# A change to a kernel

A Trainium2 kernel in raw Bass for eight cores. Each change is traced through the code before it is run; then its result is given, and at the end why.

## The inputs

From the reference program:

~~~python
kernel_name = 'mk_adj_resnorm_d1_adj_r2_a68433'
_drawn_inputs = setup_inputs
def setup_inputs(seed: int=0):
    np.random.seed(seed)
    _w = jnp.asarray
    def _rec_inputs():
        import jax
        import jax.numpy as jnp
        _gk = jax.random.key(seed)
        x = 7.22e-05 + 1 * jax.random.normal(jax.random.fold_in(_gk, 1), (3327, 512), jnp.float32)
        _w = (1.0 + jnp.arange(3327, dtype=jnp.float32)) ** (-0.5)
        _w = _w / _w.mean()
        _pij = jnp.clip(0.00480914 * _w[:, None] * _w[None, :], 0.0, 1.0)
        _a = jax.random.uniform(jax.random.fold_in(_gk, 2), (3327, 3327)) < _pij
        adj = _a.astype(jnp.int32)
        return (x, adj)
    x, adj = _rec_inputs()
    def _L0_gnn_setup():
        import jax, jax.numpy as jnp
        import numpy as np
        N, D, O = (4096, 512, 512)
        key = jax.random.key(seed)
        ks = jax.random.split(key, 6)
        s = 1.0 / np.sqrt(D)
        x = jax.random.normal(ks[0], (N, D), dtype=jnp.float32)
        adj = jax.random.randint(ks[1], (N, N), 0, 2, dtype=jnp.int32)
        Wf = jax.random.normal(ks[2], (D, D), dtype=jnp.float32) * s
        Wg = jax.random.normal(ks[3], (D, D), dtype=jnp.float32) * s
        W = jax.random.normal(ks[4], (D, O), dtype=jnp.float32) * s
        bf = jnp.zeros((D,), dtype=jnp.float32)
        bg = jnp.zeros((D,), dtype=jnp.float32)
        bW = jnp.zeros((O,), dtype=jnp.float32)
        return {'x': x, 'adj': adj, 'Wf': Wf, 'bf': bf, 'Wg': Wg, 'bg': bg, 'W': W, 'bW': bW}
    _L0_gnn_all = _L0_gnn_setup()
    _L0_gnn_in = {k: v for k, v in _L0_gnn_all.items() if k in ('Wf', 'bf', 'Wg', 'bg', 'W', 'bW')}
    del _L0_gnn_all
    return {'x': x, 'adj': adj, 'L0_gnn_Wf': _L0_gnn_in['Wf'], 'L0_gnn_bf': _L0_gnn_in['bf'], 'L0_gnn_Wg': _L0_gnn_in['Wg'], 'L0_gnn_bg': _L0_gnn_in['bg'], 'L0_gnn_W': _L0_gnn_in['W'], 'L0_gnn_bW': _L0_gnn_in['bW']}
def setup_inputs(seed=0):
    import zlib
    import numpy as np
    out = dict(_drawn_inputs(seed))
    spreads = {'L0_gnn_bf': (0.0, 0.1), 'L0_gnn_bg': (0.0, 0.46), 'L0_gnn_bW': (0.0, 0.1)}
    factors = {}
    for name, (base, spread) in spreads.items():
        noise = np.random.default_rng([zlib.crc32(name.encode()), seed]).standard_normal(out[name].shape)
        drawn = base * np.exp(spread * noise) if base else spread * noise
        out[name] = jnp.asarray(drawn.astype(out[name].dtype))
    for name, factor in factors.items():
        out[name] = (out[name] * factor).astype(out[name].dtype)
    return out
~~~

## The kernel

This version passes the check below. Parts that the changes do not touch are left out, as marked.

~~~python
from contextlib import ExitStack
import concourse.bass as bass
from concourse import mybir
ALU = mybir.AluOpType
ACT = mybir.ActivationFunctionType
AX = mybir.AxisListType
F32 = mybir.dt.float32
F16 = mybir.dt.float16
BF16 = mybir.dt.bfloat16
I32 = mybir.dt.int32
RED_MAX = bass.bass_isa.ReduceOp.max
NCORES = 8
P = 128
EPS = 1e-5
TOP = 14
PSCALE = float(2 ** TOP)
MASKED = float(2.0 ** 126)
PAD_BIAS = -1e30
LEAST_MAX = float(2.0 ** -30)
EXPONENT_BITS = 0x7F800000
HALF_BIAS = float(127 << 22)
SCALE_BITS = float((TOP + 2 * 127) << 23)
def gnn_kernel(nc, xq, xT, x_nat, adjT, x_rows, Wf, bf_cols, WgT, bg_cols, W, bW, out):
    KC, NQ = xq.shape[1:]
    T, D = x_nat.shape[1:]
    HQ = NQ // 2
    QT = HQ // 2
    ROWS = [min(P, NQ - i * P) for i in range(-(-NQ // P))]
    NR = len(ROWS)
    NPAIR = T // 2
    assert NQ == 4 * QT and NR == 4 and ROWS[-1] < P and T % 2 == 0 and KC * P == D
    SUM_GROWTH = 2.0 ** -12
    assert T * P < 2 ** 12
# ... lines 34 to 39 stand in the diff
    END_GROUPS = (4, 2, 2)
    END_TILES = sum(END_GROUPS)
    START_TILES = 12
    TAIL_TILES = 4
    Y_CUT = D // 2
    WARM_UP = 6
    HALVES = ((0, HQ), (HQ, NQ))
    FULL = (T - END_TILES) // 2
    units = [(2 * p, 2, 0, NQ) for p in range(FULL)]
# ... lines 49 to 55 left out
    soft += [(a, 2, 0, NQ) for a in range(START_TILES, T, 2)]
# ... lines 57 to 61 left out
    with ExitStack() as ctx:
        def sb(name, shape, dt):
            return ctx.enter_context(nc.sbuf_tensor(name, shape, dt))
        def sem(name):
            return ctx.enter_context(nc.semaphore(name))
# ... lines 67 to 74 stand in the diff
        att = S[:, :, :].rearrange("p t n -> p (t n)").bitcast(F16).rearrange("p (t h s n) -> p t h s n", t=T, h=2, s=2)
        adj_t = sb("adj_t", [P, ADJ_RING, 2, NQ], I32)
        sign = sb("sign", [P, SIGN_RING, 2 * NQ], BF16)
        v32 = sb("v32", [P, V_RING, 2, D], F32)
        qs = sb("qs", [P, 2, KC, NQ], F16)
        nb = sb("nb", [P, NQ], F32)
        top = sb("top", [P, 2, NQ], F32)
        total = sb("total", [P, 2, NQ], F32)
        row = sb("row", [P, NQ], F32)
        fold = sb("fold", [P, 2, HQ], F32)
        m_all = sb("m_all", [P, NQ], F32)
        ident = sb("ident", [P, P], F32)
        ones = sb("ones", [P, P], F32)
# ... lines 88 to 90 left out
        Wf_s = in_S(0, KC, D)
        WgT_s = in_S(KC * D, KC, D)
        xq_s = in_S(2 * KC * D, KC, NQ)
        f32 = in_S(2 * KC * D + KC * NQ, KC, NQ)
        fbg = in_S(2 * KC * D + 2 * KC * NQ, 1, NQ)[:, 0, :]
        xs_flat = xs[:, 0:2 * FULL, :, :].rearrange("p t s d -> p (t s d)").bitcast(F32)
        E_SIZE = 2 * NQ
        E = xs_flat[:, 0:E_RING * E_SIZE].rearrange("p (r n) -> p r n", r=E_RING)
        W_AT = E_RING * E_SIZE
        W_n = xs_flat[:, W_AT:W_AT + KC * D].rearrange("p (c d) -> p c d", c=KC)
        Ws = xs_flat[:, W_AT + KC * D:W_AT + 2 * KC * D].bitcast(F16).rearrange("p (s c d) -> p s c d", s=2, c=KC)
        Y_AT = W_AT + 2 * KC * D
        y = xs_flat[:, Y_AT:Y_AT + NR * D].rearrange("p (h d) -> p h d", h=NR)
        bWs = xs_flat[:, Y_AT + NR * D:Y_AT + (NR + 1) * D]
        u_s = qs
        Y_PARTS = [(i, 0, D, bank) for i, bank in enumerate((0, 1, 4))] + [(3, 0, Y_CUT, 5), (3, Y_CUT, D, 2)]
        bf_c = sb("bf_c", [P, KC], F32)
        bg_c = sb("bg_c", [P, KC], F32)
# ... lines 109 to 120 stand in the diff
        table_loaded = sb("table_loaded", [P, 1], F32)
        top_col = sb("top_col", [P, NQ // QT], F32)
        fin = sb("fin", [P, 6, NR], F32)
        RECIPROCAL, FACTOR, VARIANCE, RSTD, MINUS_MEAN, SHIFT = range(6)
        bn6 = sb("bn6", [P, len(Y_PARTS), 6], F32)
        bn2 = sb("bn2", [P, NR, 2], F32)
        ps = ctx.enter_context(nc.psum_tensor("ps", [P, 8, 512], F32))
        F_BANK, Q_BANK, NB_BANK = 0, 4, 0
        U_BANKS, SUM_BANK = (2, 3, 6, 7), 5
        TURN_BANK, MAX_BANK = (6, 4), (7, 5)
        f_in = [sem(f"f_in{k}") for k in range(KC)]
        wf0_in = [sem(f"wf0_in{h}") for h in range(2)]
        wg_in = [sem(f"wg_in{k}") for k in range(KC)]
        biases_in, w_in, bW_in, y_in = sem("biases_in"), sem("w_in"), sem("bW_in"), sem("y_in")
        x_in = [sem(f"x_in{n}") for n in range(NX)]
        adj_in = [sem(f"adj_in{n}") for n in range(ADJ_RING)]
        v_in = [sem(f"v_in{n}") for n in range(V_RING)]
# ... lines 138 to 147 stand in the diff
        v_scaled, v_hi, v_lo_early, v_lo = sem("v_scaled"), sem("v_hi"), sem("v_lo_early"), sem("v_lo")
        scores_done, evacuated, sign_ready, masked = (sem("scores_done"), sem("evacuated"), sem("sign_ready"),
                                                      sem("masked"))
        topped, folded, row_top, turned = sem("topped"), sem("folded"), sem("row_top"), sem("turned")
        col_ready, spread, m_ready = sem("col_ready"), sem("spread"), sem("m_ready")
        lowered, lowered_early, exp_done = sem("lowered"), sem("lowered_early"), sem("exp_done")
        att_hi, att_lo = sem("att_hi"), sem("att_lo")
        summed, row_total, sum_done, factor_ready = sem("summed"), sem("row_total"), sem("sum_done"), sem("factor_ready")
        W_hi, W_lo, u_done, u_hi, u_lo = sem("W_hi"), sem("W_lo"), sem("u_done"), sem("u_hi"), sem("u_lo")
        y_biased, y_done, y_ready = sem("y_biased"), sem("y_done"), sem("y_ready")
# ... lines 158 to 167 stand in the diff
            return len([end for end in GROUP_PAIRS if end <= pair])
        def stats_of(g):
            a, b = XGROUPS[g]
            return (X_STAT + a if g else X0_STAT), X_STAT + b
        def slot_of(u):
            a, n, lo, hi = units[u]
            bank = 2 * ((u + 1) % SLOTS)
            flat = ps[:, bank:bank + 2, :].rearrange("p b n -> p (b n)")
            return flat.rearrange("p (t n) -> p t n", t=1024 // (512 if hi - lo == NQ else 256))[:, 0:n, 0:hi - lo]
# ... lines 177 to 182 left out
        def spread_over(vec, unit):
            a, n, lo, hi = unit
            return vec[:, lo:hi].unsqueeze(1).to_broadcast([P, n, hi - lo])
# ... lines 186 to 191 left out
        def adj_slot(pair):
            return (pair - NPAIR) % ADJ_RING
# ... lines 194 to 206 left out
        def _(sp):
# ... lines 208 to 211 left out
            for k in range(KC):
                sp.dma_start(WgT_s[:, k, :], WgT[:, k, :]).then_inc(wg_in[k], 16)
# ... lines 214 to 219 left out
            for n, (a, b) in enumerate(XPIECES):
# ... lines 221 to 223 left out
                sp.dma_start(x_all[:, a:b, :], xT[:, a:b, :]).then_inc(x_in[n], 16)
# ... lines 225 to 231 left out
            for pair in range(ADJ_RING, NPAIR):
# ... lines 233 to 237 left out
            sp.dma_start(W_n, W).then_inc(w_in, 16)
            for i, n in enumerate(ROWS):
                sp.dma_start(y[0:n, i, :], x_rows[i * P:i * P + n, :]).then_inc(y_in, 16)
            sp.dma_start(bWs, bW.rearrange("(a d) -> a d", a=1).to_broadcast([P, D])).then_inc(bW_in, 16)
            for pair in range(V_RING + V_EARLY, NPAIR):
# ... lines 243 to 247 left out
        @block.gpsimd
        def _(pool):
            nc.gpsimd.memset(ident[:, :], 0.0).then_inc(ident_zeroed, 1)
            pool.wait_ge(ident_zeroed, 1)
            nc.gpsimd.affine_select(out=ident[:, :], in_=ident[:, :], compare_op=ALU.not_equal, fill=1.0, base=0,
# ... lines 253 to 287 stand in the diff
                nc.gpsimd.tensor_tensor(V[:, tiles, 1, :], v32[:, pair % V_RING, :, :], V[:, tiles, 0, :],
                                        ALU.subtract).then_inc(v_lo_early, 1)
            pool.wait_ge(m_ready, 1)
            for n in POOL_LOWERS:
                lower(nc.gpsimd, n).then_inc(lowered_early, 1)
            for n, unit in enumerate(soft):
                a, _, lo, hi = unit
                e = ring(E, n % E_RING, unit)
                pool.wait_ge(exp_done, n + 1)
                if a == 0:
                    nc.gpsimd.tensor_copy(total[:, :, lo:hi], e).then_inc(summed, 1)
                else:
                    pool.wait_ge(summed, n)
# ... lines 301 to 307 stand in the diff
                                    ALU.add).then_inc(y_biased, 1)
            short = slice(0, ROWS[-1])
            nc.gpsimd.tensor_tensor(y[short, NR - 1, :], y[short, NR - 1, :], bWs[short, :], ALU.add).then_inc(y_biased, 1)
            for i, n in enumerate(ROWS):
                pool.wait_ge(variance_ready, i + 1)
                nc.gpsimd.tensor_tensor(fin[0:n, RSTD, i:i + 1], fin[0:n, VARIANCE, i:i + 1], neg_half[0:n, :],
                                        ALU.pow).then_inc(rstd_ready, 1)
                if i < NR - 1:
                    pool.wait_ge(rstd_ready, i + 1)
                    nc.gpsimd.tensor_tensor(fin[:, SHIFT, i:i + 1], fin[:, MINUS_MEAN, i:i + 1],
                                            fin[:, RSTD, i:i + 1], ALU.mult).then_inc(shift_ready, 1)
        @block.scalar
        def _(act):
            for h in range(2):
                columns = slice(h * D // 2, (h + 1) * D // 2)
                act.dma_start(Wf_s[:, 0, columns], Wf[:, 0, columns]).then_inc(wf0_in[h], 16)
            act.dma_start(bf_c[:, :], bf_cols).then_inc(biases_in, 16)
# ... lines 325 to 328 left out
            def x_scale(pair):
                act.wait_ge(x_scaled, group_of(pair) + 1)
                tiles = slice(2 * pair, 2 * pair + 2)
                nc.scalar.activation(x_all[:, tiles, :], x_all[:, tiles, :], ACT.Copy,
                                     scale=col(sX[group_of(pair)])).then_inc(xs_scaled, 1)
            def x_high(pair):
                act.wait_ge(xs_scaled, pair + 1)
                tiles = slice(2 * pair, 2 * pair + 2)
                nc.scalar.copy(xs[:, tiles, 0, :], x_all[:, tiles, :]).then_inc(xs_hi, 1)
            def x_split(pair):
                x_scale(pair)
                x_high(pair)
            def x_bound(n):
                a, b = XPIECES[n]
                act.wait_ge(x_in[n], 16)
                first = (a - XPIECES[ACT_PIECES][0]) * D
                nc.scalar.activation(spare[:, first:first + (b - a) * D], x_all[:, a:b, :].rearrange("p t d -> p (t d)"),
                                     ACT.Square, accum_out=stats[:, X_STAT + n:X_STAT + n + 1]).then_inc(x_bounds, 1)
            def v_split(pair):
# ... lines 348 to 351 left out
                if pair < V_EARLY:
                    nc.scalar.activation(x, x, ACT.Copy, scale=col(sV)).then_inc(v_scaled, 1)
                    act.wait_ge(v_scaled, pair + 1)
                    nc.scalar.copy(hi, x).then_inc(v_hi, 1)
                else:
                    nc.scalar.activation(hi, x, ACT.Copy, scale=col(sV)).then_inc(v_hi, 1)
# ... lines 358 to 368 left out
            def copy_max(h):
                act.wait_ge(spread, h + 1)
                lo, hi = HALVES[h]
                nc.scalar.copy(m_all[:, lo:hi], ps[:, MAX_BANK[h], 0:HQ]).then_inc(m_ready, 1)
            def f_bias(m):
# ... lines 374 to 398 stand in the diff
            for n in range(ACT_PIECES, NX):
                x_bound(n)
            act.wait_ge(x_bounds, NX - ACT_PIECES)
            next_v, next_x = 0, GROUP_PAIRS[1]
            for u in range(2, NU):
                for _ in range(2 if u in X_TWICE else 1):
                    if next_x < NPAIR:
                        x_split(next_x)
# ... lines 407 to 413 left out
            def soften(n):
# ... lines 415 to 421 left out
                if a + tiles < T:
                    last = nc.scalar.activation(e, s, ACT.Exp)
                else:
                    nc.scalar.activation(e[:, 0:tiles - 1, :], s[:, 0:tiles - 1, :], ACT.Exp)
                    last = nc.scalar.activation(e[:, tiles - 1, :], s[:, tiles - 1, :], ACT.Exp, bias=pad_bias[:, :])
                last.then_inc(exp_done, 1)
                act.wait_ge(exp_done, n + 1)
                nc.scalar.activation(weights(unit, 0), halved(e, unit), ACT.Copy, scale=PSCALE).then_inc(att_hi, 1)
# ... lines 430 to 434 left out
            for n in range(SPLIT_SOFT, NS):
                soften(n)
                if n >= V_SOFT and next_v < NPAIR:
# ... lines 438 to 440 left out
            nc.scalar.activation(Ws[:, 0, :, :], W_n, ACT.Copy, scale=col(sW)).then_inc(W_hi, 1)
            for c in range(KC):
                act.wait_ge(u_done, c + 1)
                nc.scalar.activation(u_s[:, 0, c, :], ps[:, U_BANKS[c], 0:NQ], ACT.Copy,
                                     scale=SUM_GROWTH / PSCALE).then_inc(u_hi, 1)
            for i in range(NR - 1):
                act.wait_ge(shift_ready, i + 1)
                nc.scalar.activation(y[:, i, :], y[:, i, :], ACT.Identity, bias=fin[:, SHIFT, i:i + 1],
                                     scale=fin[:, RSTD, i:i + 1]).then_inc(out_ready, 1)
        @block.vector
        def _(dve):
            links = [0]
            def link(ins):
                links[0] += 1
                ins.then_inc(prep, 1)
                dve.wait_ge(prep, links[0])
            def amax(k, src):
                return nc.vector.tensor_reduce(stats[:, k:k + 1], src, AX.X if len(src.shape) == 2 else AX.XY, ALU.max,
# ... lines 459 to 472 stand in the diff
                return amax(X_STAT + n, x_all[:, a:b, :])
            def v_low(pair):
                dve.wait_ge(v_hi, pair + 1)
                tiles = slice(2 * pair, 2 * pair + 2)
                nc.vector.scalar_tensor_tensor(V[:, tiles, 1, :], v32[:, pair % V_RING, :, :], col(sV),
# ... lines 478 to 501 stand in the diff
            for k in range(KC):
                dve.wait_ge(f_in[k], 32 if k else 16)
                amax(XQ_STAT + k, xq_s[:, k, :])
                if k == 0:
                    for h in range(2):
# ... lines 507 to 554 stand in the diff
            for k in range(1, KC):
# ... lines 556 to 564 stand in the diff
                nc.vector.scalar_tensor_tensor(tiles_of(S, unit), slot_of(u), col(kX[group_of(unit[0] // 2)]),
                                               spread_over(nb, unit), ALU.mult, ALU.max).then_inc(evacuated, 1)
            def mask(u):
                unit = units[u]
                dve.wait_ge(evacuated, u + 1)
                dve.wait_ge(sign_ready, u + 1)
                nc.vector.scalar_tensor_tensor(tiles_of(S, unit), ring(sign, u % SIGN_RING, unit), MASKED, tiles_of(S, unit),
                                               ALU.mult, ALU.min).then_inc(masked, 1)
            tops = [0]
            def raise_top(u):
                a, n, lo, hi = units[u]
                dve.wait_ge(masked, u + 1)
                for b in range(a, a + n, 2):
                    if u == 0:
                        nc.vector.tensor_copy(top[:, :, lo:hi], S[:, b:b + 2, lo:hi]).then_inc(topped, 1)
                    else:
                        dve.wait_ge(topped, tops[0])
                        nc.vector.tensor_tensor(top[:, :, lo:hi], top[:, :, lo:hi], S[:, b:b + 2, lo:hi],
                                                ALU.max).then_inc(topped, 1)
                    tops[0] += 1
# ... lines 585 to 592 left out
            def max_column(h):
                dve.wait_ge(turned, h + 1)
                nc.vector.tensor_reduce(top_col[0:QT, 2 * h:2 * h + 2],
                                        ps[0:QT, TURN_BANK[h], 0:2 * P].rearrange("p (h n) -> p h n", h=2), AX.X,
# ... lines 597 to 599 left out
            def some_v():
                if next_v[0] < NPAIR:
# ... lines 602 to 605 left out
                lower(nc.vector, n).then_inc(lowered, 1)
            def weights_low(n):
                unit = soft[n]
                dve.wait_ge(att_hi, n + 1)
                nc.vector.scalar_tensor_tensor(weights(unit, 1), halved(ring(E, n % E_RING, unit), unit), PSCALE,
# ... lines 611 to 632 stand in the diff
            lower_unit(0)
            lower_unit(1)
            lower_unit(2)
            weights_low(0)
            mask(NU - 3)
# ... lines 638 to 640 left out
            mask(NU - 2)
            raise_top(NU - 3)
            evacuate(NU - 1)
            weights_low(3)
            mask(NU - 1)
            raise_top(NU - 2)
# ... lines 647 to 652 left out
            for n in range(SPLIT_SOFT, NS):
                if n + 1 < NS:
                    lower_unit(n + 1)
                weights_low(n)
                if n >= V_SOFT:
# ... lines 658 to 665 stand in the diff
            link(nc.vector.reciprocal(col(out_unit), col(out_unit)))
            dve.wait_ge(W_hi, 1)
            nc.vector.scalar_tensor_tensor(Ws[:, 1, :, :], W_n, col(sW), Ws[:, 0, :, :], ALU.mult,
                                           ALU.subtract).then_inc(W_lo, 1)
            for c in range(KC):
                dve.wait_ge(u_hi, c + 1)
                nc.vector.scalar_tensor_tensor(u_s[:, 1, c, :], ps[:, U_BANKS[c], 0:NQ], SUM_GROWTH / PSCALE,
                                               u_s[:, 0, c, :], ALU.mult, ALU.subtract).then_inc(u_lo, 1)
            dve.wait_ge(sum_done, 1)
            for n, tiles in ((P, slice(0, NR - 1)), (ROWS[-1], slice(NR - 1, NR))):
                link(nc.vector.reciprocal(fin[0:n, RECIPROCAL, tiles], ps[0:n, SUM_BANK, tiles]))
                nc.vector.tensor_scalar(fin[0:n, FACTOR, tiles], fin[0:n, RECIPROCAL, tiles], sc[0:n, out_unit:out_unit + 1],
                                        None, ALU.mult).then_inc(factor_ready, 1)
            dve.wait_ge(y_biased, 2)
            dve.wait_ge(factor_ready, 2)
            def residual(part):
# ... lines 682 to 684 left out
                nc.vector.scalar_tensor_tensor(y[0:n, i, lo:hi], ps[0:n, bank, 0:hi - lo], fin[0:n, FACTOR, i:i + 1],
                                               y[0:n, i, lo:hi], ALU.mult, ALU.add).then_inc(y_ready, 1)
# ... lines 687 to 694 left out
            def variance(i):
                dve.wait_ge(mean_ready, i + 1)
                n = ROWS[i]
                if i < NR - 1:
                    nc.vector.tensor_scalar(fin[0:n, MINUS_MEAN, i:i + 1], bn2[0:n, i, 0:1], -1.0, None, ALU.mult)
                nc.vector.tensor_scalar(fin[0:n, VARIANCE, i:i + 1], bn2[0:n, i, 1:2], EPS, None,
                                        ALU.add).then_inc(variance_ready, 1)
# ... lines 702 to 717 left out
            nc.vector.tensor_scalar(y[0:n, LAST, :], y[0:n, LAST, :], bn2[0:n, LAST, 0:1], fin[0:n, RSTD, LAST:LAST + 1],
                                    ALU.subtract, ALU.mult).then_inc(last_out_ready, 1)
        @block.tensor
        def _(pe):
            pe.wait_ge(ones_ready, 1)
            for _ in range(WARM_UP):
                nc.tensor.matmul(ps[:, Q_BANK, 0:P], ones[:, :], ones[:, :], start=True, stop=True)
            for k, m in [(0, m) for m in range(KC)] + [(k, m) for m in range(KC) for k in range(1, KC)]:
                pe.wait_ge(f_in[k], 32 if k else 16)
                if k == 0:
                    pe.wait_ge(wf0_in[2 * m // KC], 16)
                last = nc.tensor.matmul(ps[:, F_BANK + m, 0:NQ], Wf_s[:, k, m * P:(m + 1) * P], xq_s[:, k, :],
# ... lines 730 to 746 stand in the diff
                dst = slot_of(u)
                if first == 0:
                    pe.wait_ge(xs_lo, (a + n) // 2)
                    if u >= SLOTS:
                        pe.wait_ge(evacuated, u - SLOTS + 1)
                for j in range(first, last_tile):
                    for k in range(KC):
                        x_hi, x_lo = (xs[:, a + j, s, k * P:(k + 1) * P] for s in range(2))
                        q_high, q_rest = (qs[:, s, k, lo:hi] for s in range(2))
                        if u == 0 and j == 0:
                            pe.wait_ge(q_hi, k + 1)
                        nc.tensor.matmul(dst[:, j, :], x_hi, q_high, start=(k == 0), stop=False)
                        nc.tensor.matmul(dst[:, j, :], x_lo, q_high, start=False, stop=False)
                        if u == 0 and j == 0:
                            pe.wait_ge(q_lo, k + 1)
                        last = nc.tensor.matmul(dst[:, j, :], x_hi, q_rest, start=False, stop=(k == KC - 1))
                if last_tile == n:
                    last.then_inc(scores_done, 1)
            def turn_max(h):
                pe.wait_ge(row_top, h + 1)
                for g in range(2):
                    start = HALVES[h][0] + g * QT
                    last = nc.tensor.transpose(ps[0:QT, TURN_BANK[h], g * P:(g + 1) * P], row[:, start:start + QT], ident[:, :])
                last.then_inc(turned, 1)
            def spread_max(h):
                pe.wait_ge(col_ready, h + 1)
                for g in range(2):
                    k = 2 * h + g
                    last = nc.tensor.transpose(ps[:, MAX_BANK[h], g * QT:(g + 1) * QT],
                                               top_col[0:QT, k:k + 1].to_broadcast([QT, P]), ident[0:QT, 0:QT])
                last.then_inc(spread, 1)
            def attend(t, lo, hi, n, chunks=range(KC)):
# ... lines 779 to 781 left out
                w_hi, w_lo = (att[:, t, h, s, :] for s in range(2))
                for c in chunks:
                    dst = ps[:, U_BANKS[c], lo:hi].rearrange("p (h n) -> p h n", n=HQ)
                    x_hi, x_lo = (V[:, t, s, c * P:(c + 1) * P] for s in range(2))
                    nc.tensor.matmul(dst, x_hi, w_hi, start=(t == 0 and lo == 0), stop=False)
                    nc.tensor.matmul(dst, x_hi, w_lo, start=False, stop=False)
                    last = nc.tensor.matmul(dst, x_lo, w_hi, start=False, stop=(t == T - 1))
                return last
# ... lines 790 to 804 stand in the diff
                elif u != LAST_UNIT[0] + 2:
                    scores(u)
            for t in range(START_TILES):
                attend(t, *HALVES[0], t // 2)
                if t == START_TILES - 6:
                    turn_max(1)
                if t == START_TILES - 5:
                    spread_max(1)
            for t in range(START_TILES):
                attend(t, *HALVES[1], SPLIT_SOFT + t // 2)
# ... lines 815 to 821 stand in the diff
            pe.wait_ge(row_total, 1)
            for i, n in enumerate(ROWS):
                last = nc.tensor.matmul(ps[0:n, SUM_BANK, i:i + 1], row[:, i * P:i * P + n], ones[:, 0:1],
                                        start=True, stop=True)
            last.then_inc(sum_done, 1)
            pe.wait_ge(W_lo, 1)
            for i, lo, hi, bank in Y_PARTS:
# ... lines 829 to 831 left out
                dst = ps[0:ROWS[i], bank, 0:hi - lo]
                for k in range(KC):
                    pe.wait_ge(u_lo, k + 1)
                    u_hi_k, u_lo_k = (u_s[:, s, k, rows] for s in range(2))
                    nc.tensor.matmul(dst, u_hi_k, Ws[:, 0, k, lo:hi], start=(k == 0), stop=False)
                    nc.tensor.matmul(dst, u_hi_k, Ws[:, 1, k, lo:hi], start=False, stop=False)
                    last = nc.tensor.matmul(dst, u_lo_k, Ws[:, 0, k, lo:hi], start=False, stop=(k == KC - 1))
                last.then_inc(y_done, 1)
def build_program(nc, shapes, out_shape):
    args = [nc.dram_tensor(name, shape, I32 if name == "adjT" else F32, kind="ExternalInput").ap()
# ... lines 842 to 880 left out
~~~

## The check

Each version is built for the chip and then run in the instruction-level simulator with its race detector on. The run must end, and the outputs must be finite and agree with the reference within bounds. A version can fail by a data race, a semaphore race, a deadlock, NaN or inf, wrong values, a read of memory that it has not written, or a refusal by the build. The simulator fills memory that was never written with NaN and refuses most reads of bytes that still belong to an earlier tile.

## Change 1, to the kernel above

~~~diff
--- before.py
+++ after.py
@@ -34,6 +34,10 @@
     XPIECES = [(0, 4), (4, 8), (8, 12), (12, 16), (16, 20), (20, 24), (24, T)]
     XGROUPS = [(0, 1), (1, 2), (2, 4), (4, len(XPIECES))]
     NG = len(XGROUPS)
+    JOIN_WIDTH = (4,) + (1,) * (NG + 1)
+    JOIN_BANKS = ((0, 1), (2, 3), (0, 1), (0, 1), (6, 7), (0, 1))
+    NJ = len(JOIN_WIDTH)
+    W_JOIN = NJ - 1
     GROUP_PAIRS = [XPIECES[b - 1][1] // 2 for _, b in XGROUPS]
     ACT_PIECES = 5
     ADJ_RING, SIGN_RING, V_RING, E_RING, SLOTS = 4, 3, 3, 3, 3
@@ -67,8 +71,6 @@
         xs = sb("xs", [P, T, 2, D], F16)
         V = sb("V", [P, T, 2, D], F16)
         xs_late = xs[:, T - 8:T, :, :].rearrange("p t s d -> p (t s d)")
-        Wg_s = xs_late[:, 0:2 * KC * D].rearrange("p (s c d) -> p s c d", s=2, c=KC)
-        f_s = xs_late[:, 2 * KC * D:2 * KC * (D + NQ)].rearrange("p (s c n) -> p s c n", s=2, c=KC)
         spare = xs_late.bitcast(F32)
         x_all = V[:, :, :, :].rearrange("p t s d -> p t (s d)").bitcast(F32)
         S = sb("S", [P, T, NQ], F32)
@@ -109,12 +111,11 @@
         neg_bg = sb("neg_bg", [P, KC], F32)
         NX = len(XPIECES)
         X0_STAT, X_STAT = 0, 1
-        XQ_STAT, WF_STAT, BF_STAT = (X_STAT + NX + i * KC for i in range(3))
-        WG_STAT = BF_STAT + 1
-        W_STAT = WG_STAT + KC
-        NSTAT = W_STAT + 1
+        XQ_STAT, WF_STAT, WG_STAT = (X_STAT + NX + i * KC for i in range(3))
+        NSTAT = WG_STAT + KC
         stats = sb("stats", [P, NSTAT], F32)
-        stats_all = sb("stats_all", [P, NSTAT], F32)
+        peak = sb("peak", [P, NJ, 4], F32)
+        peak_row = sb("peak_row", [4, NJ], F32)
         sc = sb("sc", [P, 32], F32)
         pad_bias = sb("pad_bias", [P, 1], F32)
         neg_half = sb("neg_half", [P, 1], F32)
@@ -138,10 +139,10 @@
         ident_zeroed, ident_ready, ones_ready, half_ready = (sem("ident_zeroed"), sem("ident_ready"),
                                                              sem("ones_ready"), sem("half_ready"))
         nbg_ready, fbg_ready, f_done, f_ready = sem("nbg_ready"), sem("fbg_ready"), sem("f_done"), sem("f_ready")
-        f_bound, f_scaled, f_hi, f_lo = sem("f_bound"), sem("f_scaled"), sem("f_hi"), sem("f_lo")
-        wg_scaled, wg_hi, wg_lo = sem("wg_scaled"), sem("wg_hi"), sem("wg_lo")
         q_done, q_hi, q_lo, nb_done, nb_ready = sem("q_done"), sem("q_hi"), sem("q_lo"), sem("nb_done"), sem("nb_ready")
-        stats_ready, stats_joined, x_bounds, prep = sem("stats_ready"), sem("stats_joined"), sem("x_bounds"), sem("prep")
+        peak_ready, peak_turned, peak_joined, peak_spread = (sem("peak_ready"), sem("peak_turned"), sem("peak_joined"),
+                                                             sem("peak_spread"))
+        x_bounds, prep = sem("x_bounds"), sem("prep")
         x_scaled, q_scaled, w_scaled = sem("x_scaled"), sem("q_scaled"), sem("w_scaled")
         v_scale_ready = sem("v_scale_ready")
         xs_scaled, xs_hi, xs_lo = sem("xs_scaled"), sem("xs_hi"), sem("xs_lo")
@@ -158,10 +159,10 @@
         bn_done, mean_ready, variance_ready = sem("bn_done"), sem("mean_ready"), sem("variance_ready")
         rstd_ready, shift_ready = sem("rstd_ready"), sem("shift_ready")
         out_ready, last_out_ready, stored = sem("out_ready"), sem("last_out_ready"), sem("stored")
-        mXq, mWf, mWg, mF, mQ, mW = range(6)
-        sWg, sF, sQ, sW, sV = range(6, 11)
-        mX, sX, kX = (range(11 + i * NG, 11 + (i + 1) * NG) for i in range(3))
-        kQ, out_unit, exponent = (11 + 3 * NG + i for i in range(3))
+        mXq, mWf, mWg, mBf, mF, mQ, mW = range(7)
+        sQ, sW, sV = range(7, 10)
+        mX, sX, kX = (range(10 + i * NG, 10 + (i + 1) * NG) for i in range(3))
+        out_unit, exponent = (10 + 3 * NG + i for i in range(2))
         def col(k):
             return sc[:, k:k + 1]
         def group_of(pair):
@@ -253,35 +254,13 @@
                                     pattern=[[-1, P]], channel_multiplier=1).then_inc(ident_ready, 1)
             nc.gpsimd.memset(neg_half[:, :], -0.5).then_inc(half_ready, 1)
             pool.wait_ge(half_ready, 1)
-            def join(n, a, b):
-                pool.wait_ge(stats_ready, n + 1)
-                nc.gpsimd.partition_all_reduce(stats_all[:, a:b], stats[:, a:b], P, RED_MAX).then_inc(stats_joined, 1)
             def x_low(pair):
                 pool.wait_ge(xs_hi, pair + 1)
                 tiles = slice(2 * pair, 2 * pair + 2)
                 nc.gpsimd.tensor_tensor(xs[:, tiles, 1, :], x_all[:, tiles, :], xs[:, tiles, 0, :],
                                         ALU.subtract).then_inc(xs_lo, 1)
-            join(0, XQ_STAT, BF_STAT + 1)
-            join(1, WG_STAT, WG_STAT + KC)
-            def wg_low(k):
-                pool.wait_ge(wg_hi, k + 1)
-                nc.gpsimd.tensor_tensor(Wg_s[:, 1, k, :], WgT_s[:, k, :], Wg_s[:, 0, k, :], ALU.subtract).then_inc(wg_lo, 1)
-            for k in range(KC - 1):
-                wg_low(k)
-            join(2, *stats_of(0))
-            wg_low(KC - 1)
-            x_low(0)
-            join(3, *stats_of(1))
-            for pair in range(1, GROUP_PAIRS[1]):
+            for pair in range(NPAIR):
                 x_low(pair)
-            for g in range(2, NG):
-                if g < NG - 1:
-                    join(g + 2, *stats_of(g))
-                for pair in range(GROUP_PAIRS[g - 1], GROUP_PAIRS[g]):
-                    x_low(pair)
-                    if pair == GROUP_PAIRS[NG - 2] - 2:
-                        pool.wait_ge(x_bounds, NX - ACT_PIECES)
-                        join(NG + 1, *stats_of(NG - 1))
             for pair in range(V_EARLY):
                 pool.wait_ge(v_hi, pair + 1)
                 tiles = slice(2 * pair, 2 * pair + 2)
@@ -301,7 +280,6 @@
                     nc.gpsimd.tensor_tensor(total[:, :, lo:hi], total[:, :, lo:hi], e, ALU.add).then_inc(summed, 1)
             pool.wait_ge(summed, NS)
             nc.gpsimd.tensor_tensor(row[:, :], total[:, 0, :], total[:, 1, :], ALU.add).then_inc(row_total, 1)
-            join(NG + 2, W_STAT, W_STAT + 1)
             pool.wait_ge(y_in, 16 * NR)
             pool.wait_ge(bW_in, 16)
             nc.gpsimd.tensor_tensor(y[:, 0:NR - 1, :], y[:, 0:NR - 1, :], bWs.unsqueeze(1).to_broadcast([P, NR - 1, D]),
@@ -374,25 +352,17 @@
                 act.wait_ge(f_done, m + 1)
                 nc.scalar.activation(f32[:, m, :], ps[:, F_BANK + m, 0:NQ], ACT.Identity,
                                      bias=bf_c[:, m:m + 1]).then_inc(f_ready, 1)
-            f_bias(0)
-            f_bias(1)
             for m in range(KC):
-                if m >= 2:
-                    f_bias(m)
-                act.wait_ge(wg_scaled, m + 1)
-                nc.scalar.copy(Wg_s[:, 0, m, :], WgT_s[:, m, :]).then_inc(wg_hi, 1)
-                act.wait_ge(f_ready, m + 1)
-                nc.scalar.activation(f_s[:, 0, m, :], f32[:, m, :], ACT.Copy, scale=col(sF)).then_inc(f_hi, 1)
+                f_bias(m)
             x_high(0)
-            x_scale(1)
+            x_split(1)
+            for pair in range(GROUP_PAIRS[0], GROUP_PAIRS[1]):
+                x_split(pair)
             act.wait_ge(q_scaled, 1)
             for m in range(KC):
                 act.wait_ge(q_done, m + 1)
-                nc.scalar.activation(qs[:, 0, m, :], ps[:, Q_BANK + m, 0:NQ], ACT.Copy, scale=col(kQ)).then_inc(q_hi, 1)
-            x_high(1)
+                nc.scalar.activation(qs[:, 0, m, :], ps[:, Q_BANK + m, 0:NQ], ACT.Copy, scale=col(sQ)).then_inc(q_hi, 1)
             edge_sign(0)
-            for pair in range(GROUP_PAIRS[0], GROUP_PAIRS[1]):
-                x_split(pair)
             act.wait_ge(nb_done, 1)
             nc.scalar.copy(nb[:, :], ps[:, NB_BANK, 0:NQ]).then_inc(nb_ready, 1)
             edge_sign(1)
@@ -459,14 +429,19 @@
                                                apply_absolute_value=True)
             def scale_of(dst, maximum, n=1):
                 bounds = sc[:, maximum:maximum + n]
-                link(nc.vector.tensor_scalar(bounds, bounds, LEAST_MAX, None, ALU.max))
                 exponents = sc[:, exponent:exponent + n].bitcast(I32)
                 link(nc.vector.tensor_scalar(exponents, bounds.bitcast(I32), EXPONENT_BITS, None, ALU.bitwise_and))
                 return nc.vector.tensor_scalar(sc[:, dst:dst + n].bitcast(I32), exponents, -1.0, SCALE_BITS, ALU.mult,
                                                ALU.add)
-            def joined(n, dst, a, b):
-                dve.wait_ge(stats_joined, n + 1)
-                link(nc.vector.tensor_reduce(col(dst), stats_all[:, a:b], AX.X, ALU.max))
+            def peak_over_partitions(n):
+                dve.wait_ge(peak_turned, n + 1)
+                w = JOIN_WIDTH[n]
+                nc.vector.tensor_reduce(peak_row[0:w, n:n + 1], ps[0:w, JOIN_BANKS[n][0], 0:P], AX.X,
+                                        ALU.max).then_inc(peak_joined, 1)
+            def take_peak(n, dst):
+                dve.wait_ge(peak_spread, n + 1)
+                w = JOIN_WIDTH[n]
+                link(nc.vector.tensor_scalar(sc[:, dst:dst + w], ps[:, JOIN_BANKS[n][1], 0:w], LEAST_MAX, None, ALU.max))
             def x_max(n):
                 a, b = XPIECES[n]
                 dve.wait_ge(x_in[n], 16)
@@ -478,24 +453,23 @@
                                                V[:, tiles, 0, :], ALU.mult, ALU.subtract).then_inc(v_lo, 1)
             def q_low(m):
                 dve.wait_ge(q_hi, m + 1)
-                nc.vector.scalar_tensor_tensor(qs[:, 1, m, :], ps[:, Q_BANK + m, 0:NQ], col(kQ), qs[:, 0, m, :],
+                nc.vector.scalar_tensor_tensor(qs[:, 1, m, :], ps[:, Q_BANK + m, 0:NQ], col(sQ), qs[:, 0, m, :],
                                                ALU.mult, ALU.subtract).then_inc(q_lo, 1)
             def unscale(dst, s, t):
                 link(nc.vector.tensor_tensor(col(dst), col(s), col(t), ALU.mult))
                 link(nc.vector.reciprocal(col(dst), col(dst)))
-            def x_group(g):
+            def x_peak(g):
                 if XGROUPS[g][1] == NX:
-                    dve.wait_ge(stats_joined, g + 3)
-                    sums = stats_all[:, X_STAT + ACT_PIECES:X_STAT + NX].bitcast(I32)
+                    dve.wait_ge(x_bounds, NX - ACT_PIECES)
+                    sums = stats[:, X_STAT + ACT_PIECES:X_STAT + NX].bitcast(I32)
                     link(nc.vector.tensor_scalar(sums, sums, 1, None, ALU.logical_shift_right))
                     link(nc.vector.tensor_scalar(sums, sums, HALF_BIAS, None, ALU.add))
-                joined(g + 2, mX[g], *stats_of(g))
+                a, b = stats_of(g)
+                nc.vector.tensor_reduce(peak[:, g + 1, 0:1], stats[:, a:b], AX.X, ALU.max).then_inc(peak_ready, 1)
+            def x_group(g):
+                take_peak(g + 1, mX[g])
                 scale_of(sX[g], mX[g]).then_inc(x_scaled, 1)
                 dve.wait_ge(x_scaled, g + 1)
-            def f_low(m):
-                dve.wait_ge(f_hi, m + 1)
-                nc.vector.scalar_tensor_tensor(f_s[:, 1, m, :], f32[:, m, :], col(sF), f_s[:, 0, m, :], ALU.mult,
-                                               ALU.subtract).then_inc(f_lo, 1)
             nc.vector.memset(ones[:, :], 1.0).then_inc(ones_ready, 1)
             dve.wait_ge(ident_ready, 1)
             nc.vector.tensor_scalar(pad_bias[:, :], ident[:, P - 1:P], PAD_BIAS, None, ALU.mult)
@@ -507,48 +481,35 @@
                         dve.wait_ge(wf0_in[h], 16)
                 amax(WF_STAT + k, Wf_s[:, k, :])
             dve.wait_ge(biases_in, 32)
-            amax(BF_STAT, bf_c[:, :]).then_inc(stats_ready, 1)
             nc.vector.tensor_scalar(neg_bg[:, :], bg_c[:, :], -1.0, None, ALU.mult).then_inc(nbg_ready, 1)
             for k in range(KC):
                 dve.wait_ge(wg_in[k], 16)
-                last = amax(WG_STAT + k, WgT_s[:, k, :])
-                if k == KC - 1:
-                    last.then_inc(stats_ready, 1)
-                if k == 1:
-                    dve.wait_ge(stats_joined, 1)
-                    nc.vector.tensor_reduce(sc[:, mXq:mXq + 2], stats_all[:, XQ_STAT:BF_STAT].rearrange(
-                        "p (g c) -> p g c", c=KC), AX.X, ALU.max).then_inc(f_bound, 1)
-                elif k == 2:
-                    dve.wait_ge(f_bound, 1)
-                    nc.vector.tensor_scalar(col(mF), col(mXq), col(mWf), float(D), ALU.mult, ALU.mult).then_inc(f_bound, 1)
-                elif k == 3:
-                    dve.wait_ge(f_bound, 2)
-                    nc.vector.tensor_tensor(col(mF), col(mF), stats_all[:, BF_STAT:BF_STAT + 1], ALU.add).then_inc(f_bound, 1)
-            dve.wait_ge(f_bound, 3)
-            joined(1, mWg, WG_STAT, WG_STAT + KC)
-            link(nc.vector.tensor_scalar(col(mQ), col(mF), col(mWg), float(D), ALU.mult, ALU.mult))
-            scale_of(sWg, mWg, 3).then_inc(f_scaled, 1)
-            dve.wait_ge(f_scaled, 1)
-            for k in range(KC):
-                nc.vector.tensor_scalar(WgT_s[:, k, :], WgT_s[:, k, :], col(sWg), None, ALU.mult).then_inc(wg_scaled, 1)
-            unscale(kQ, sWg, sF)
-            nc.vector.tensor_tensor(col(kQ), col(kQ), col(sQ), ALU.mult).then_inc(q_scaled, 1)
-            f_low(0)
+                amax(WG_STAT + k, WgT_s[:, k, :])
+            link(nc.vector.tensor_reduce(peak[:, 0, 3:4], bf_c[:, :], AX.X, ALU.max, apply_absolute_value=True))
+            nc.vector.tensor_reduce(peak[:, 0, 0:3], stats[:, XQ_STAT:NSTAT].rearrange("p (g c) -> p g c", c=KC), AX.X,
+                                    ALU.max).then_inc(peak_ready, 1)
             assert XGROUPS[0][1] == 1 and XGROUPS[1] == (1, 2)
             first, end = XPIECES[0]
             dve.wait_ge(x_in[0], 16)
             amax(X_STAT, x_all[:, first:end // 2, :])
-            f_low(1)
-            amax(X0_STAT, x_all[:, end // 2:end, :]).then_inc(stats_ready, 1)
-            f_low(2)
+            link(amax(X0_STAT, x_all[:, end // 2:end, :]))
+            x_peak(0)
+            peak_over_partitions(0)
+            take_peak(0, mXq)
+            link(nc.vector.tensor_scalar(col(mF), col(mXq), col(mWf), float(D), ALU.mult, ALU.mult))
+            link(nc.vector.tensor_tensor(col(mF), col(mF), col(mBf), ALU.add))
+            link(nc.vector.tensor_scalar(col(mQ), col(mF), col(mWg), float(D), ALU.mult, ALU.mult))
+            scale_of(sQ, mQ).then_inc(q_scaled, 1)
+            dve.wait_ge(q_scaled, 1)
+            peak_over_partitions(1)
             x_group(0)
             nc.vector.tensor_scalar(x_all[:, 0:2, :], x_all[:, 0:2, :], col(sX[0]), None, ALU.mult).then_inc(xs_scaled, 1)
-            f_low(3)
-            x_max(1).then_inc(stats_ready, 1)
-            dve.wait_ge(q_scaled, 1)
-            for m in range(KC):
-                q_low(m)
+            unscale(kX[0], sQ, sX[0])
+            link(x_max(1))
+            x_peak(1)
+            peak_over_partitions(2)
             x_group(1)
+            unscale(kX[1], sQ, sX[1])
             dve.wait_ge(f_ready, KC)
             dve.wait_ge(nbg_ready, 1)
             nc.vector.tensor_scalar(fbg, f32[:, 0, :], neg_bg[:, 0:1], None, ALU.mult).then_inc(fbg_ready, 1)
@@ -556,9 +517,14 @@
                 dve.wait_ge(fbg_ready, k)
                 nc.vector.scalar_tensor_tensor(fbg, f32[:, k, :], neg_bg[:, k:k + 1], fbg, ALU.mult,
                                                ALU.add).then_inc(fbg_ready, 1)
-            unscale(kX[0], sQ, sX[0])
-            unscale(kX[1], sQ, sX[1])
             x_max(2)
+            for m in range(KC):
+                q_low(m)
+            link(x_max(3))
+            x_peak(2)
+            peak_over_partitions(3)
+            x_group(2)
+            unscale(kX[2], sQ, sX[2])
             def evacuate(u):
                 unit = units[u]
                 dve.wait_ge(scores_done, u + 1)
@@ -611,22 +577,24 @@
                                                weights(unit, 0), ALU.mult, ALU.subtract).then_inc(att_lo, 1)
             for u in range(LAST_UNIT[0] + 1):
                 evacuate(u)
-                if u < ACT_PIECES - 3:
-                    last = x_max(u + 3)
-                    if u + 4 == XGROUPS[2][1] or u + 4 == ACT_PIECES:
-                        last.then_inc(stats_ready, 1)
-                if u == ACT_PIECES - 2:
+                if u == 1:
+                    link(x_max(4))
+                    x_peak(3)
+                if u == 3:
+                    peak_over_partitions(4)
+                    x_group(3)
+                    unscale(kX[3], sQ, sX[3])
+                if u > 1:
+                    raise_top(u - 1)
+                mask(u)
+                if u == 0:
+                    raise_top(u)
+                if u == 2:
+                    peak_over_partitions(4)
                     x_group(3)
                     unscale(kX[3], sQ, sX[3])
                     nc.vector.tensor_reduce(col(sV), sc[:, sX[0]:sX[0] + NG], AX.X, ALU.min).then_inc(v_scale_ready, 1)
                     dve.wait_ge(v_scale_ready, 1)
-                if u > 1:
-                    raise_top(u - 1)
-                mask(u)
-                if u == 0:
-                    x_group(2)
-                    unscale(kX[2], sQ, sX[2])
-                    raise_top(u)
             fold_max(0)
             max_column(0)
             evacuate(NU - 3)
@@ -658,8 +626,10 @@
                     some_v()
                 if n == NS - 3:
                     dve.wait_ge(w_in, 16)
-                    amax(W_STAT, W_n).then_inc(stats_ready, 1)
-            joined(NG + 2, mW, W_STAT, W_STAT + 1)
+                    nc.vector.tensor_reduce(peak[:, W_JOIN, 0:1], W_n, AX.XY, ALU.max,
+                                            apply_absolute_value=True).then_inc(peak_ready, 1)
+            peak_over_partitions(W_JOIN)
+            take_peak(W_JOIN, mW)
             scale_of(sW, mW).then_inc(w_scaled, 1)
             dve.wait_ge(w_scaled, 1)
             link(nc.vector.tensor_scalar(col(out_unit), col(sV), col(sW), SUM_GROWTH, ALU.mult, ALU.mult))
@@ -730,17 +700,41 @@
                                         start=(k == 0), stop=(k == KC - 1))
                 if k == KC - 1:
                     last.then_inc(f_done, 1)
+            def turn_peak(n):
+                pe.wait_ge(peak_ready, n + 1)
+                w = JOIN_WIDTH[n]
+                nc.tensor.transpose(ps[0:w, JOIN_BANKS[n][0], 0:P], peak[:, n, 0:w], ident[:, :]).then_inc(peak_turned, 1)
+            def spread_peak(n):
+                pe.wait_ge(peak_joined, n + 1)
+                w = JOIN_WIDTH[n]
+                nc.tensor.transpose(ps[:, JOIN_BANKS[n][1], 0:w], peak_row[0:w, n:n + 1].to_broadcast([w, P]),
+                                    ident[0:w, 0:w]).then_inc(peak_spread, 1)
+            def q_part(k, m):
+                last = nc.tensor.matmul(ps[:, Q_BANK + m, 0:NQ], WgT_s[:, k, m * P:(m + 1) * P], f32[:, k, :],
+                                        start=(k == 0), stop=(k == KC - 1))
+                if k == KC - 1:
+                    last.then_inc(q_done, 1)
+            pe.wait_ge(ident_ready, 1)
             for k in range(KC):
-                pe.wait_ge(wg_lo, k + 1)
-                pe.wait_ge(f_lo, k + 1)
+                pe.wait_ge(wg_in[k], 16)
+                pe.wait_ge(f_ready, k + 1)
+                if k == 2:
+                    pe.wait_ge(f_ready, KC)
                 for m in range(KC):
-                    w_hi, w_lo = (Wg_s[:, h, k, m * P:(m + 1) * P] for h in range(2))
-                    dst = ps[:, Q_BANK + m, 0:NQ]
-                    nc.tensor.matmul(dst, w_hi, f_s[:, 0, k, :], start=(k == 0), stop=False)
-                    nc.tensor.matmul(dst, w_hi, f_s[:, 1, k, :], start=False, stop=False)
-                    last = nc.tensor.matmul(dst, w_lo, f_s[:, 0, k, :], start=False, stop=(k == KC - 1))
-                    if k == KC - 1:
-                        last.then_inc(q_done, 1)
+                    q_part(k, m)
+                    if (k, m) == (0, 1):
+                        pe.wait_ge(f_ready, 2)
+                        turn_peak(0)
+                    if (k, m) == (0, 3):
+                        spread_peak(0)
+                    if (k, m) == (2, 0):
+                        turn_peak(1)
+                    if (k, m) == (2, 1):
+                        spread_peak(1)
+                    if (k, m) == (3, 2):
+                        turn_peak(2)
+                    if (k, m) == (3, 3):
+                        spread_peak(2)
             def scores(u, first=0, last_tile=None):
                 a, n, lo, hi = units[u]
                 last_tile = n if last_tile is None else last_tile
@@ -790,15 +784,26 @@
             for u in range(NU):
                 if u == SLOTS - 1:
                     pe.wait_ge(nb_ready, 1)
+                    pe.wait_ge(x_scaled, 3)
                 if u == LAST_UNIT[0] + 1:
-                    pe.wait_ge(ident_ready, 1)
                     scores(u)
                     turn_max(0)
                     scores(u + 1, 0, 1)
                     spread_max(0)
                     scores(u + 1, 1)
+                elif u == 0:
+                    scores(u)
+                    turn_peak(3)
+                elif u == 2:
+                    scores(u)
+                    turn_peak(4)
+                elif u == 3:
+                    scores(u, 0, 1)
+                    spread_peak(4)
+                    scores(u, 1)
                 elif u == 1:
                     scores(u, 0, 1)
+                    spread_peak(3)
                     pe.wait_ge(fbg_ready, KC)
                     nc.tensor.matmul(ps[:, NB_BANK, 0:NQ], ones[:, :], fbg, start=True, stop=True).then_inc(nb_done, 1)
                     scores(u, 1)
@@ -815,7 +820,10 @@
             FIRST_FULL = 2 * SPLIT_SOFT - START_TILES // 2
             for t in range(START_TILES, T - TAIL_TILES):
                 attend(t, 0, NQ, FIRST_FULL + t // 2)
+            turn_peak(W_JOIN)
             for c in range(KC):
+                if c == 1:
+                    spread_peak(W_JOIN)
                 for t in range(T - TAIL_TILES, T):
                     last = attend(t, 0, NQ, FIRST_FULL + t // 2, [c])
                 last.then_inc(u_done, 1)
~~~

### Trace

**1. The diff, hunk by hunk.**
- Constants: NG = 4, `JOIN_WIDTH` = (4,1,1,1,1,1), NJ = 6, W_JOIN = 5, six bank pairs.
- SBUF: the views `Wg_s` and `f_s` go. `stats_all` goes. `peak` [P,6,4] and `peak_row` [4,6] arrive. The stats columns are renumbered.
- Semaphores: `stats_ready`, `stats_joined` and the f/wg split semaphores go. `peak_ready`, `peak_turned`, `peak_joined` and `peak_spread` arrive. The columns of `sc` are renumbered.
- GpSimd: every `join` and `wg_low` goes, leaving a plain `x_low` loop.
- ScalarE: f and Wg are no longer split, `x_split` of pairs 1 to 3 moves ahead of `q_hi`, and `sQ` replaces `kQ`.
- VectorE: `peak_over_partitions`, `take_peak`, `x_peak`, a new prologue, and new blocks at u == 1, 2 and 3 of the main loop. The W maximum goes through join 5.
- TensorE: `turn_peak`, `spread_peak`, an fp32 Q matmul, and new branches in the unit loop and the tail.

**2. Join numbering.** `x_peak(g)` writes `peak[:, g + 1, 0:1]`, so groups 0 to 3 use joins 1 to 4 and W uses join 5. `peak_ready` reaches 1 with join 0, 2 to 5 with the groups and 6 with W. `turn_peak(n)` waits for n + 1, and TensorE issues joins 0 to 5 in order. These counts agree. Every `peak` column is written before its increment: join 0 writes columns 3:4 under `link`, then 0:3 with the increment.

**3. Early banks.** Does `turn_peak(0)` into bank 0 overwrite an F result still needed? `pe.wait_ge(f_ready, 2)` places it after the ScalarE reads of banks 0 and 1. Join 1 in banks 2 and 3 comes after `pe.wait_ge(f_ready, KC)`. Join 2 reuses 0 and 1. `turn_peak(2)` needs `peak_ready` 3, which DVE raises only after the linked `take_peak(0)`, so the reads of banks 0 and 1 are finished. These close.

**4. Prologue waiting.** Can ScalarE and VectorE block each other now that pairs 2 and 3 are split before `q_hi`? Those splits need `x_scaled` 2, hence `peak_spread` 3, hence TensorE's `spread_peak(2)` at (3,3). TensorE needs `f_ready` 4, which `f_bias` gives before any split, and `wg_in`. DVE reaches `x_group(1)` without a wait on `q_hi`. There is no cycle.

**5. Join 3.** `turn_peak(3)` follows `scores(0)`, and `peak_ready` 4 comes from `x_peak(2)` after all the `q_low` calls. `spread_peak(3)` follows the first tile of `scores(1)`, which needs `xs_lo` 2. The NB matmul into bank 0 then follows `spread_peak(3)`, whose wait on `peak_joined` 4 covers DVE's read. `scores(2)` takes banks 0 and 1 after `nb_ready` and `pe.wait_ge(x_scaled, 3)`. This closes as well.

**6. Join 4, first use.** Trip u = 1 on DVE runs `x_max(4)` and `x_peak(3)`, giving `peak_ready` 5. Trip u = 2 runs evacuate(2), raise_top(1), mask(2), then `peak_over_partitions(4)`, for which TensorE's `turn_peak(4)` after `scores(2)` supplies `peak_turned` 5. `peak_joined` becomes 5. `x_group(3)` waits for `peak_spread` 5. TensorE issues that after tile 0 of `scores(3)`, which needs `evacuated` 1 and `xs_lo` 4, both reachable. `x_scaled` becomes 4, `kX[3]` is written, and `sV` is taken. Banks 6 and 7 held Q, already evacuated, and `slot_of` uses only banks 0 to 5.

**7. Join 4 again.** Trip u = 3 matches a second block:
`if u == 3:` / `peak_over_partitions(4)` / `x_group(3)` / `unscale(kX[3], sQ, sX[3])`.
Is it exclusive with the block at u == 2? No. They are separate `if` statements on different trips of one loop, so group 3 is taken twice. Its waits `peak_turned` 5 and `peak_spread` 5 are already met, so it does not hang. Banks 6 and 7 still hold the same numbers, so the values come out equal. The ordering is another matter.

**8. What the second pass writes.** `scale_of(sX[3], mX[3]).then_inc(x_scaled, 1)` rewrites the sX[3] column and brings `x_scaled` to 5. The following `dve.wait_ge(x_scaled, g + 1)` asks for 4, reached on trip 2, and so passes at once. The next instruction, from `unscale`, is `tensor_tensor(col(dst), col(s), col(t), ALU.mult)`, reading sX[3] as written by the instruction just before, on the same engine, with no effective wait. The VectorE page of the Trainium skill says that the drain between two Vector instructions does not make a same-engine read after a write safe. This write and read are unordered on every schedule.

**9. The other readers of sX[3].** ScalarE's `x_scale` reads `col(sX[group_of(pair)])` after `act.wait_ge(x_scaled, group_of(pair) + 1)`. For group 3, pairs from 8 on, that is 4, met on trip 2. No printed line holds such a read until the trip 3 rewrite is over, nor holds the rewrite until earlier reads end. Lines 407 to 413 and X_TWICE are left out, so how far ScalarE has got is not settled here. Step 8 does not depend on it.

**10. Later effect on counts.** `peak_joined` becomes 6 on trip 3. `spread_peak(W_JOIN)` waits for 6, so it no longer waits for DVE's `peak_over_partitions(W_JOIN)`. TensorE issues it after chunk 0 of the last tiles, and its read of `peak_row[0:1, 5:6]` is unordered with the one write of that column. An early read would see unwritten NaN. All these increments come from one engine in program order, so the matter is a missing order on data rather than competing increments.

**11. Remaining places.** Join 5 uses banks 0 and 1, and the Y matmuls into them come after `u_lo`, behind the linked `take_peak`. The new transposes are fp32 from SBUF to PSUM with matching identity sizes, and each DVE instruction reads at most one PSUM tensor. GpSimd touches no PSUM. No other fault shows.

**12. Weighing.** The build and the prologue should go through. The first fault met is at u = 3: the repeated `x_group(3)` has a wait already satisfied, so sX[3] is read with nothing ordering it after its rewrite. The unordered `peak_row` read at the W join comes much later. Equal values on the second pass would hide the fault numerically, but the race detector should report it. The forecast is a data race.

Verdict before the run: it fails with a data race (chance of passing: 4 in 100).

### Result

The version failed with a data race.

~~~text
RaceCondition: Single-core race (core 0)
WRITE(sc) without proper synchronization with prior op READ(sc) which is Activation instruction #37, but this WRITE is only synchronized with Activation instructions through #28.
Prior Instruction I-331 : ACT Activation wait:S[x_scaled]>=4 out=[dt.float32@V_set+8192:[[13312, 128], [1, 1024]]] in=[dt.float32@V_set+8192:[[13312, 128], [1, 1024]], 0, dt.float32@sc_set+17:[[32, 128], [1, 1]], 0] func=ActivationFunctionType.Copy  update:S[xs_scaled]++1
Current Instruction I-746 : DVE TensorScalarPtr wait:S[prep]>=30 out=[dt.int32@sc_set+17:[[32, 128], [1, 1]]] in=[dt.int32@sc_set+23:[[32, 128], [1, 1]], -1, 2248146944] op0=AluOpType.mult reverse0=False op1=AluOpType.add reverse1=False apply_transpose=False is_tensor_scalar_addr=False is_scalar_tensor_tensor=False is_tensor_tensor_scan=False negate_second_output=False  update:S[x_scaled]++1
~~~

## Trying a fix

Step 7 found the repeated `x_group(3)`. The message shows the hazard step 9 left open: DVE I-746 rewrites `sc` column 17, `sX[3]`, while I-331, a ScalarE `x_scale` released by `x_scaled` 4, may still read it. Only the `u == 3` block needs removing.

~~~diff
--- before.py
+++ after.py
@@ -581,8 +581,4 @@
                     link(x_max(4))
                     x_peak(3)
-                if u == 3:
-                    peak_over_partitions(4)
-                    x_group(3)
-                    unscale(kX[3], sQ, sX[3])
                 if u > 1:
                     raise_top(u - 1)
~~~

Column 17 is then written once, before `x_scaled` reaches 4, so every group 3 read follows it. The `u == 2` block still supplies `kX[3]` and `sV`. `peak_joined` stops at 5 there, so `spread_peak(W_JOIN)`, which waits for 6, again waits for the W maximum, and no wait asks for a higher count. The remaining risk is a fault in the W join or the tail that the early race hid; the printed orders there close. Chance of passing: 91 in 100.

The patched version passed the check.

The check now passes, which confirms that the second block was the fault; the patched version was not run on a chip. It is a cure: the rewrite of `sX[3]` is gone, no order is added, and the block at `u == 2` keeps join 4, so no part of the change's aim is given up. The same deletion brings `peak_joined` back in step for the W join, the other affected place, though no run tested that alone.

## Why change 1 failed

A write needs an order after the earlier reads of the same bytes, even when it stores equal values; the rule comes from the message. Before the change `x_group` was called once per group, so each `sX` column was written before the count that releases its readers, and never again.

On a chip the reported pair looks harmless by the code: the second pass rewrites the same bits, since banks 6 and 7 and the sources are unchanged (not run). The extra `peak_joined` count, however, leaves the read of `peak_row` at the W join unordered, which could give a wrong scale (not run).

The trace in hindsight. The forecast was right. Step 7 found the repeated `x_group(3)`, and step 9 named the pair the message reports but left it open. Step 12 is false: "The first fault met is at u = 3: the repeated `x_group(3)` has a wait already satisfied, so sX[3] is read with nothing ordering it after its rewrite". The fault first met is the rewrite itself, against the earlier ACT read. Step 8's same-engine read comes after that write and no run shows it. Step 10's count is right, 6 increments before the W join; no run shows its effect, and the patched version lacks the extra count.

To carry over. When a block that publishes a value and raises a counting semaphore is moved within a loop, check that the old copy is gone: a second run rewrites data whose readers the first count released, and its extra increments can let a later wait on the same semaphore pass too early.
